# A change to a kernel

A Trainium2 kernel in raw Bass. Each change is traced through the code before it is run; then its result is given, and at the end why.

## The inputs

The reference program's inputs, by name, type and shape:

~~~text
x: float32 [128, 64, 128]
adj: float32 [64, 64]
L0_gnn_W1: float32 [128, 128]
L0_gnn_b1: float32 [128]
L0_gnn_W2: float32 [128, 128]
L0_gnn_b2: float32 [128]
L0_ffn_Wg: float32 [128, 8]
L0_ffn_bg: float32 [8]
L0_ffn_W1: float32 [8, 128, 512]
L0_ffn_b1: float32 [8, 512]
L0_ffn_W2: float32 [8, 512, 128]
L0_ffn_b2: float32 [8, 128]
L1_gnn_Wg0: float32 [128, 128]
L1_gnn_bg0: float32 [128]
L1_gnn_Wg1: float32 [128, 128]
L1_gnn_bg1: float32 [128]
L1_gnn_Wih: float32 [4, 512, 128]
L1_gnn_Whh: float32 [4, 512, 128]
L1_gnn_bih: float32 [4, 512]
L1_gnn_bhh: float32 [4, 512]
L1_ffn_W1: float32 [128, 512]
L1_ffn_b1: float32 [512]
L1_ffn_Wg: float32 [512, 8]
L1_ffn_bg: float32 [8]
L1_ffn_Wd: float32 [8, 512, 128]
L1_ffn_bd: float32 [8, 128]
~~~

## The kernel

This version passes the check below. Parts that the changes do not touch are left out, as marked.

~~~python
from contextlib import ExitStack
import concourse.bass as bass
from concourse import mybir
F32 = mybir.dt.float32
I32 = mybir.dt.int32
BF16 = mybir.dt.bfloat16
ALU = mybir.AluOpType
ACT = mybir.ActivationFunctionType
AX = mybir.AxisListType
ds = bass.ds
P = 128
N = 64
D = 128
B = 128
TILES = B * N // P
GT = 4
GROUPS = TILES // GT
GC = GT * P
HID = 512
C = HID // P
E = 8
EPS = 1e-5
# ... lines 23 to 28 stand in the diff
SLOTS1 = -(-((B * N + E * (P - 1)) // P * P) // SLOT_TILE) * SLOT_TILE
CONSTS = 11 + E
IROW = max(2 * REGION, P)
ROW = 2 * D + 1
NOWHERE = float(1 << 20)
BIAS_ROWS = SKIPS * GATES + E * C + C + 1
STEPS = N - 2
HALF = N // 2
SECT = 64
PASSES = 3
LEAVES = (0, 10, 20, 27, HALF)
RANGE, MARGIN = 2.002, 1e-3
# ... lines 41 to 47 stand in the diff
STRETCH = 4.0
NOW = STEPS // 2
EARLY = (PASSES - 1) * (len(LEAVES) - 2)
AT_ROOT = GROUPS - 1
DEPTH, BEHIND = 4, 4
Y_RING = 8
# ... lines 54 to 56 left out
class Chain:
    def __init__(self, eng, sem):
        self.eng, self.sem, self.n = eng, sem, 0
    def __call__(self, ins):
        ins.then_inc(self.sem, 1)
        self.n += 1
        self.eng.wait_ge(self.sem, self.n)
    def put(self, ins):
        ins.then_inc(self.sem, 1)
        self.n += 1
        return self.n
    def need(self, n):
        if n:
            self.eng.wait_ge(self.sem, n)
    def reset(self):
        if self.n:
# ... lines 73 to 82 stand in the diff
    for g in range(2 * turns + 3, last + 1):
        step(g, g % 2, g // 2)
def dot(dve, junk, a, b, out):
    return dve.tensor_tensor_reduce(out=junk, in0=a, in1=b, scale=1.0, scalar=0.0, op0=ALU.mult, op1=ALU.add,
                                    accum_out=out)
def spectrum(nc, k, sem, A, loads, x_tok):
    with ExitStack() as own:
        def sb(name, shape, dtype=F32):
            return own.enter_context(nc.sbuf_tensor("h_" + name, shape, dtype))
        def col(name, rows=P):
            return sb(name, [rows, 1])[:, :]
        pivot, minus = sb("pivot", [P, P]), sb("minus", [P, N])
        M = sb("M", [N, P])
# ... lines 96 to 98 left out
        half_B, root = sb("half_B", [P, N]), sb("root", [P, N])
        deg, scale, offd = sb("deg", [P, N]), sb("scale", [P, N]), sb("offd", [N, N])
# ... lines 101 to 111 left out
        both, upper_half, lower_half = (sb(n, [P, P], BF16) for n in ("both", "upper_half", "lower_half"))
        swap, below = sb("swap", [P, P]), sb("below", [P, P])
        diag2, coup2, need = sb("diag2", [P, HALF]), sb("coup2", [P, HALF]), sb("need", [P, N])
# ... lines 115 to 125 left out
        rows, rows2 = sb("rows", [BIAS_ROWS, P]), sb("rows2", [SKIPS * GATES, P])
        ps, ident, ones, BDU, BDUT, BDAT = k.ps, k.ident, k.ones, k.BDU, k.BDUT, k.BDAT
# ... lines 128 to 137 left out
        ch, s_load = k.ch, k.s_load
        block = own.enter_context(nc.Block())
# ... lines 140 to 197 left out
            def normalized(g, tiles):
                if g >= 2:
                    pool.wait_ge(s_tokens, g - 1)
                for j in range(tiles):
                    n = g * GT + j
                    last = pool.tensor_scalar(k.ZB[g % 2][:, j * P:(j + 1) * P], k.X[:, n, :], k.mean[:, n:n + 1],
                                              k.rstd[:, n:n + 1], ALU.subtract, ALU.mult)
                last.then_inc(s_z, 1)
# ... lines 206 to 295 left out
            def normalized(g):
                if g >= 2:
                    act.wait_ge(s_tokens, g - 1)
                for j in range(GT // 2, GT):
                    n = g * GT + j
                    last = act.activation(k.ZB[g % 2][:, j * P:(j + 1) * P], k.X[:, n, :], ACT.Identity,
                                          bias=k.vb[:, n:n + 1], scale=k.rstd[:, n:n + 1])
                last.then_inc(s_za, 1)
# ... lines 304 to 666 left out
def token_stats(dve, k, g, s_stats):
    for j in range(GT):
        last = dve.bn_stats(k.st6[:, ds(g * GT + j, 1), :].rearrange("p a s -> p (a s)"),
                            k.X[:, ds(g * GT + j, 1), :].rearrange("p a d -> p (a d)"))
    last.then_inc(s_stats, 1)
def norm_scale(dve, k, link, s_std, s_std_done):
    me, ve, mo, vo = k.st6[:, :, 1], k.st6[:, :, 2], k.st6[:, :, 4], k.st6[:, :, 5]
# ... lines 674 to 677 left out
    link(dve.scalar_tensor_tensor(out=k.va[:, :], in0=k.va[:, :], scalar=0.25, in1=k.vb[:, :],
                                  op0=ALU.mult, op1=ALU.add))
# ... lines 680 to 688 left out
def norm_root(act, k, s_std, s_std_done):
    act.wait_ge(s_std, 1)
    act.activation(k.rstd[:, :], k.va[:, :], ACT.Sqrt).then_inc(s_std_done, 1)
def normalize(dve, k, g, u, s_z):
    for j in range(GT):
        last = dve.tensor_scalar(k.ZB[u][:, j * P:(j + 1) * P],
                                 k.X[:, ds(g * GT + j, 1), :].rearrange("p a d -> p (a d)"),
                                 k.mean[:, ds(g * GT + j, 1)], k.rstd[:, ds(g * GT + j, 1)],
                                 ALU.subtract, ALU.mult)
    last.then_inc(s_z, 1)
def group_of(buf, g):
    return buf[:, ds(g * GT, GT), :]
def cols(BIG, g):
    return BIG[:, ds(g * GC, GC)]
def sequences(BIG, g):
    return BIG[:, :].rearrange("h (t b) -> h t b", b=B)[:, :, ds(g * (GC // N), GC // N)]
def layer_gnn0(nc, k, sem):
    s_stats, mixed, h_ready, dn_done, o_ready, back_done, added = (
        sem("a_" + n) for n in "stats mixed h dn o back added".split())
    MIX, DN, BACK = k.ps[0:2], k.ps[2:4], k.ps[4:6]
    with ExitStack() as own:
        O = [own.enter_context(nc.sbuf_tensor(f"a_O{u}", [P, GC], F32)) for u in range(2)]
        HT = [own.enter_context(nc.sbuf_tensor(f"a_H{u}", [P, GC], F32)) for u in range(2)]
        block = own.enter_context(nc.Block())
# ... lines 713 to 734 left out
        def _(act):
            for g in range(GROUPS):
                u = g % 2
                act.wait_ge(mixed, g + 1)
                if g >= 2:
                    act.wait_ge(dn_done, g - 1)
                act.activation(HT[u][:, :], MIX[u][:, :], ACT.Relu, bias=k.b_g0up[:, :]).then_inc(h_ready, 1)
# ... lines 742 to 767 left out
    link(dve.tensor_reduce(out=m, in_=scores, axis=AX.X, op=ALU.max))
# ... lines 769 to 771 left out
    link(dve.tensor_reduce(out=top, in_=t, axis=AX.X, op=ALU.max))
# ... lines 773 to 777 left out
    def step(g, u, r):
        if isinstance(g, int) and g == GROUPS:
            return
        sp.wait_ge(z_ready, g + 1)
        sp.dma_start(group_of(zt, g), k.ZB[u][:, :].rearrange("p (t d) -> p t d", d=D)).then_inc(kept[u], 16)
# ... lines 783 to 785 left out
def gate0(nc, k, sem, z):
    s_std, s_std_done = sem("b_std"), sem("b_std_done")
    z_ready, turned, turned_sb, logits, logits_sb, s_ex, s_exd = (
# ... lines 789 to 791 left out
    TR, GA = [k.ps[0], k.ps[1]], [k.ps[2], k.ps[3]]
    with ExitStack() as own:
        m1 = own.enter_context(nc.sbuf_tensor("b_m1", [P, TILES], F32))
        m2 = own.enter_context(nc.sbuf_tensor("b_m2", [P, TILES], F32))
        ex = own.enter_context(nc.sbuf_tensor("b_ex", [P, TILES], F32))
        tm = own.enter_context(nc.sbuf_tensor("b_tm", [P, TILES, E], F32))
        block = own.enter_context(nc.Block())
        @block.sync
        def _(sp):
            keep_normalized(sp, k, z, z_ready, kept)
        @block.vector
        def _(dve):
# ... lines 804 to 807 left out
            def step(g, u, r):
                first = isinstance(g, int) and g == 0
                v, before = 1 - u, r - 1 + u
                if not (isinstance(g, int) and g >= GROUPS - 1):
                    if not first:
                        dve.wait_ge(turned, g)
                        dve.wait_ge(kept[v], before * 16 + 16)
                    normalize(dve, k, g + 1, v, z_ready)
                if not first:
                    dve.wait_ge(logits, g)
                    dve.tensor_tensor(group_of(k.LG, g - 1),
                                      GA[v][:, 0:GT * E].rearrange("p (t e) -> p t e", e=E),
                                      k.b_gate0[:, None, :].to_broadcast([P, GT, E]), ALU.add).then_inc(logits_sb, 1)
# ... lines 821 to 833 left out
        def _(act):
            norm_root(act, k, s_std, s_std_done)
            def step(g, u, r):
                if isinstance(g, int) and g == GROUPS:
                    return
                act.wait_ge(turned, g + 1)
                if not (isinstance(g, int) and g < 2):
                    act.wait_ge(logits, g - 1)
                act.activation(k.ZS[u][:, :], TR[u][:, :], ACT.Copy).then_inc(turned_sb, 1)
            sweep(act, step)
            act.wait_ge(s_ex, 1)
            act.activation(ex[:, :], m2[:, :], ACT.Exp).then_inc(s_exd, 1)
        @block.tensor
        def _(pe):
            def step(g, u, r):
                first, end = isinstance(g, int) and g == 0, isinstance(g, int) and g == GROUPS
                v = 1 - u
                if not end:
                    pe.wait_ge(z_ready, g + 1)
                    if not (isinstance(g, int) and g < 2):
                        pe.wait_ge(turned_sb, g - 1)
                    for j in range(GT):
                        c = slice(j * P, (j + 1) * P)
                        last = pe.transpose(TR[u][:, c], k.ZB[u][:, c], k.ident[:, :])
                    last.then_inc(turned, 1)
                if not first:
                    pe.wait_ge(turned_sb, g)
                    if not (isinstance(g, int) and g < 3):
                        pe.wait_ge(logits_sb, g - 2)
                    for j in range(GT):
                        last = pe.matmul(GA[v][:, j * E:(j + 1) * E], k.ZS[v][:, j * P:(j + 1) * P],
                                         k.w_gate0[:, :], start=True, stop=True)
# ... lines 866 to 881 stand in the diff
            zt = rows_of_tiles(z)
            def step(g, u, r):
                if isinstance(g, int) and g == GROUPS:
                    return
                sp.wait_ge(z_ready, g + 1)
                sp.dma_start(group_of(zt, g)[:, :, 0:D], k.ZB[u][:, :].rearrange("p (t d) -> p t d", d=D)).then_inc(kept[u], 16)
                sp.dma_start(group_of(zt, g)[:, :, D:2 * D], group_of(k.X, g)).then_inc(s_x, 16)
            sweep(sp, step)
            for u in range(2):
                sp.wait_ge(kept[u], 16 * GROUPS // 2)
            sp.wait_ge(s_x, 16 * GROUPS)
# ... lines 893 to 901 stand in the diff
                first = isinstance(g, int) and g == 0
                v, before = 1 - u, r - 1 + u
                if not first:
                    dve.wait_ge(scores, g)
                    if not (isinstance(g, int) and g < 2):
                        dve.wait_ge(logits, g - 1)
                    dve.tensor_copy(sc[:, :], SC[:, :]).then_inc(scores_sb, 1)
                if not (isinstance(g, int) and g >= GROUPS - 1):
                    if not first:
# ... lines 911 to 921 stand in the diff
                              ALU.subtract).then_inc(s_ex, 1)
            dve.wait_ge(s_exd, 1)
            link(dve.tensor_reduce(out=m[:, :], in_=tm[:, :, :], axis=AX.X, op=ALU.add))
            link(dve.reciprocal(k.W1[:, :], m[:, :]))
# ... lines 926 to 959 stand in the diff
                    if not (isinstance(g, int) and g < 2):
                        pe.wait_ge(scores_sb, g - 1)
                    for c in range(C):
                        o = slice(c * P // C, (c + 1) * P // C)
                        last = pe.matmul(SC[o, :], k.w_gate1[:, c, :], H[v][:, c, :], start=True, stop=True)
                    last.then_inc(scores, 1)
                if not end:
                    pe.wait_ge(turned_sb, g + 1)
# ... lines 968 to 973 stand in the diff
                        pe.wait_ge(logits_sb, g - 1)
                    for j in range(GT):
# ... lines 976 to 982 stand in the diff
    n = len(choices)
    cols_, tiles = slots // P, slots // block
    most = B * N // block
    RANK, TOT, LIST, SEATS = k.ps[0], k.ps[1], k.ps[2], k.ps[3]
    s_kept, s_beside = sem(f"{tag}_kept"), sem(f"{tag}_beside")
    DEEP = 4
    with ExitStack() as own:
        def mine(name, shape, dtype=F32):
            return own.enter_context(nc.sbuf_tensor(f"{tag}_{name}", shape, dtype))
        M, tot, S, slot, prod = (mine(x, [P, E, TILES]) for x in ("M", "tot", "S", "slot", "prod"))
# ... lines 993 to 995 left out
        te, ef = mine("te", [1, tiles, E]), mine("ef", [1, tiles])
# ... lines 997 to 1006 left out
        def _(sp):
            if beside is not None:
                sp.dma_start(rows_of_tiles(beside)[:, :, 2 * D:2 * D + 1], k.W1[:, :, None],
                             allow_slow_non_contiguous=True).then_inc(s_beside, 16)
                sp.wait_ge(s_beside, 16)
# ... lines 1012 to 1075 left out
        def _(act):
            act.wait_ge(placed, 1)
            with act.Fori(0, TILES * n // DEEP) as i:
                for b in range(DEEP):
                    t, c = i * (DEEP // n) + b // n, b % n
                    act.wait_ge(oh_used, i * DEEP + (b + 1))
                    act.activation(above[b][:, :], k.irow[:, 0:P], ACT.Sign,
                                   bias=before_lo[c][:, ds(t, 1)]).then_inc(ab_ready, 1)
# ... lines 1084 to 1098 left out
def route_choices(nc, k, sem):
# ... lines 1100 to 1103 left out
    TOT, RANK, LIST, SEATS = k.ps[0:2], k.ps[2:4], k.ps[4], k.ps[5]
    DEEP = 4
    with ExitStack() as own:
        def mine(name, shape, dtype=F32):
            return own.enter_context(nc.sbuf_tensor(f"r_{name}", shape, dtype))
        M = mine("M", [P, n, E, TILES], BF16)
        S, slot, prod = (mine(x, [P, n, E, TILES]) for x in ("S", "slot", "prod"))
# ... lines 1111 to 1194 left out
        def _(act):
            act.wait_ge(placed, 1)
            with act.Fori(0, TILES * n // DEEP) as i:
                for b in range(DEEP):
                    t, c = i * (DEEP // n) + b // n, b % n
                    act.wait_ge(oh_used, i * DEEP + (b + 1))
                    act.activation(above[b][:, :], k.irow[:, 0:P], ACT.Sign,
                                   bias=before_lo[:, ds(t + c * TILES, 1)]).then_inc(ab_ready, 1)
# ... lines 1203 to 1225 left out
def experts_in(nc, k, sem, z, y):
    staged, w_ready, b_ready, turned, turned_sb, up, gelu, dn, y_ready, used = (
        sem("c_" + n) for n in "staged w b turned turned_sb up gelu dn y used".split())
    HALVES = SLOT_TILE // P
    z_in = [[sem(f"c_z{u}{h}") for h in range(HALVES)] for u in range(2)]
    ahead = [sem(f"c_ahead{n}") for n in range(2)]
    y_in = [sem(f"c_y{b}") for b in range(Y_RING)]
    stored = [sem(f"c_stored{u}") for u in range(2)]
    TR, UP, Y = k.ps[0:2], [k.ps[2:4], k.ps[4:6]], k.ps[6:8]
# ... lines 1235 to 1243 left out
        rows = mine("rows", [P, D], Y_RING)
        block = own.enter_context(nc.Block())
# ... lines 1246 to 1285 left out
        def _(sp):
            def step(t, u, r):
                if isinstance(t, int) and t == NT:
                    return
                sp.wait_ge(y_ready, t + 1)
                sp.dma_start(yt[:, ds(t * HALVES, HALVES), :], ys[u][:, :, :]).then_inc(stored[u], 16)
            sweep(sp, step, NT)
            for u in range(2):
                sp.wait_ge(stored[u], 16 * (NT // 2))
# ... lines 1295 to 1314 left out
            def combine(m, b, r):
                dve.wait_ge(y_in[b], r * 16)
                dve.scalar_tensor_tensor(out=x_rows[:, ds(m * D, D)], in0=rows[b][:, :], scalar=k.W1[:, ds(m, 1)],
                                         in1=x_rows[:, ds(m * D, D)], op0=ALU.mult, op1=ALU.add).then_inc(used, 1)
# ... lines 1319 to 1326 left out
            def step(s, j, q, staging, combining):
                u = j % 2
                known = isinstance(s, int)
                if not known or s < NT - 1:
                    early = known and s < 1
                    weights(s + 1, 1 - u, None if early else s * PER, None if early else s * PER)
                if staging and (not known or s + 2 < NT):
                    stage(s + 2, u)
                if combining:
                    for n in range(2):
                        combine(s * 2 + (n - 2 * COMBINE), 2 * j + n, q - COMBINE // 4 + 1)
                if not known or s > 0:
                    biased(s - 1, 1 - u, q * 2 + (j - 1) // 2 if j else q * 2 - 1)
# ... lines 1340 to 1360 left out
            def step(t, u, r, first):
                act.wait_ge(b_ready, t + 1)
                if not (isinstance(t, int) and t < 2):
                    act.wait_ge(dn, t - 1)
                for c in range(C):
                    if c % 2 == 0:
                        act.wait_ge(up, t * PER + (c + 2) * HALVES)
                    for h in range(HALVES):
                        o = c % 2 * SLOT_TILE + h * P
                        act.activation(H[u][:, c, h * P:(h + 1) * P], UP[u][c // 2][:, o:o + P], ACT.Gelu,
                                       bias=b1[u][h][:, c:c + 1]).then_inc(gelu, 1)
                if not (isinstance(t, int) and t == NT - 1):
                    turn_out(t + 1, 1 - u)
# ... lines 1374 to 1438 left out
def experts_out(nc, k, sem, z, out):
    turned, turned_sb, up, gelu, dn, biased, y_ready = (
        sem("g_" + n) for n in "turned turned_sb up gelu dn biased y".split())
    fetched = [sem(f"g_fetched{b}") for b in range(DEPTH)]
    placed = [sem(f"g_placed{b}") for b in range(DEPTH)]
    TR, UP, Y = k.ps[0:2], [k.ps[2:4], k.ps[4:6]], k.ps[6:8]
    NT, HALVES = SLOTS1 // SLOT_TILE, SLOT_TILE // P
    with ExitStack() as own:
# ... lines 1447 to 1450 left out
        ZT, H = mine("ZT", [P, SLOT_TILE], 2), mine("H", [P, C, SLOT_TILE], 2)
        block = own.enter_context(nc.Block())
# ... lines 1453 to 1511 left out
        def _(pe):
            w2 = k.w_dn1[:, :, :, :].rearrange("p e c d -> p (e c d)")
            def turn(t, b, r):
# ... lines 1515 to 1547 left out
def inverse_root(dve, link, k, v, out, bits, half, t):
    link(dve.tensor_scalar(bits.bitcast(I32), v.bitcast(I32), 1, None, ALU.logical_shift_right))
    link.put(dve.tensor_scalar(half, v, -0.5, None, ALU.mult))
    link(dve.tensor_scalar(out.bitcast(I32), bits.bitcast(I32), -1.0, SEED, ALU.mult, ALU.add))
    for _ in range(3):
        link(dve.tensor_tensor(t, out, half, ALU.mult))
        link(dve.tensor_tensor(t, t, out, ALU.mult))
        link(dve.scalar_tensor_tensor(out=out, in0=t, scalar=1.5, in1=out, op0=ALU.add, op1=ALU.mult))
def gnn1(nc, k, sem, y):
    (scaled, z_ready, mixed, mixed_sb, up, h_ready, dn, o_ready, mix2, h2, used, fed, gated, cell, tanh_c, hid) = (
        sem("d_" + n) for n in
        "scaled z mixed mixed_sb up h dn o mix2 h2 used fed gated cell tanhc hid".split())
    fetched = [sem(f"d_fetched{b}") for b in range(AHEAD)]
    MIX, UP, DN, MIX2, GATE = [k.ps[0], k.ps[7]], k.ps[1], k.ps[2], k.ps[3], k.ps[4:7]
    USED = [0, 2, 3]
    with ExitStack() as own:
        def pair(name):
            return [own.enter_context(nc.sbuf_tensor(f"d_{name}{u}", [P, GC], F32)) for u in range(2)]
        Y = [own.enter_context(nc.sbuf_tensor(f"d_Y{b}", [P, D], F32)) for b in range(AHEAD)]
        O, HT, HS, gi, gg, go, cs, tcs = (pair(n) for n in "O H HS gi gg go cs tc".split())
        gates = {0: gi, 2: gg, 3: go}
        bits, half, root = (own.enter_context(nc.sbuf_tensor(f"d_{n}", [P, GT], F32)) for n in ("bits", "half", "root"))
        block = own.enter_context(nc.Block())
        @block.gpsimd
        def _(pool):
            for n in range(TILES):
                b = n % AHEAD
                if n >= AHEAD:
                    pool.wait_ge(used, n + 1 - AHEAD)
                pool.indirect_dma_start(Y[b][:, :], None, y,
                                        bass.IndirectOffsetOnAxis(ap=k.seat[1][:, n:n + 1], axis=0)
                                        ).then_inc(fetched[b], 16)
        @block.vector
        def _(dve):
            link = Chain(dve, k.ch)
            tt_, ts_, stt = dve.tensor_tensor, dve.tensor_scalar, dve.scalar_tensor_tensor
            def combine(n):
                b = n % AHEAD
                dve.wait_ge(fetched[b], 16 * (n // AHEAD + 1))
                stt(out=k.X[:, n, :], in0=Y[b][:, :], scalar=k.W2[:, n:n + 1], in1=k.X[:, n, :],
                    op0=ALU.mult, op1=ALU.add).then_inc(used, 1)
# ... lines 1589 to 1610 stand in the diff
                if g >= 2:
                    dve.wait_ge(mix2, g - 1)
                tt_(O[u][:, :].rearrange("p (t d) -> p t d", d=D), DN[:, :].rearrange("p (t d) -> p t d", d=D),
# ... lines 1614 to 1688 stand in the diff
                u = g % 2
                if g < GROUPS:
                    pe.wait_ge(z_ready, g + 1)
                    if g >= 2:
                        pe.wait_ge(mixed_sb, g - 1)
                    for j in range(GT):
                        c = slice(j * P, (j + 1) * P)
                        last = pe.matmul(MIX[u][:, c], k.ZB[u][:, c], k.BDAT[:, :], start=True, stop=True)
                    last.then_inc(mixed, 1)
                if g >= 1:
# ... lines 1699 to 1701 left out
                    for j in range(GT):
                        c = slice(j * P, (j + 1) * P)
                        last = pe.matmul(MIX2[:, c], O[1 - u][:, c], k.BDAT[:, :], start=True, stop=True)
                    last.then_inc(mix2, 1)
                if g < GROUPS:
                    pe.wait_ge(mixed_sb, g + 1)
                    if g >= 1:
                        pe.wait_ge(h_ready, g)
                    pe.matmul(UP[:, :], k.w_g1[:, 0, :], k.ZS[u][:, :], start=True, stop=False)
                    pe.matmul(UP[:, :], k.b_g1a[:, :], k.adjsum[:, :], start=False, stop=True).then_inc(up, 1)
# ... lines 1712 to 1721 stand in the diff
                        pe.wait_ge(o_ready, g)
                    for j in range(GT):
                        c = slice(j * P, (j + 1) * P)
# ... lines 1725 to 1730 left out
def lstm(nc, k, sem):
    fed, gate, gated, cell, tanh_c, hid = (sem("e_" + n) for n in "fed gate gated cell tanhc hid".split())
    with ExitStack() as own:
        def own_sb(name):
            return [own.enter_context(nc.sbuf_tensor(f"e_{name}{u}", [P, GC], F32)) for u in range(2)]
        gi, gf, gg, go, cs, tcs, hs = (own_sb(n) for n in ("gi", "gf", "gg", "go", "cs", "tc", "hs"))
        tmp = own_sb("tmp")
        gates = [gi, gf, gg, go]
        block = own.enter_context(nc.Block())
# ... lines 1740 to 1747 left out
        def state(i, u, s, p, wide, lanes):
# ... lines 1749 to 1774 left out
        def _(act):
            act.sem_inc(gated, 2)
            fed_before = 0
            for p, wide, lanes, pairs, base in plan():
                per_pair = 2 * (GATES * p - 1)
                with act.Fori(0, pairs) as i:
                    at = 0
                    for s in range(p):
                        order = ORDER[1:] if s == 0 else ORDER
                        for u in range(2):
                            n = i * (2 * p) + (base + 2 * s + u)
                            act.wait_ge(hid, n + 1)
                            for j in order:
# ... lines 1788 to 1790 left out
                                last = act.activation(gates[j][u][:, 0:wide * lanes], k.ps[4 * u + j][:, 0:wide * lanes],
                                                      ACT.Tanh if j == 2 else ACT.Sigmoid,
                                                      bias=k.b_lstm[:, w:w + 1])
# ... lines 1794 to 1801 left out
        def _(dve):
# ... lines 1803 to 1805 left out
            for p, wide, lanes, pairs, base in plan():
                w = wide * lanes
                per_pair = 2 * (3 * p - 1)
                with dve.Fori(0, pairs) as i:
                    at = 0
                    for s in range(p):
                        for u in range(2):
                            n = i * (2 * p) + (base + 2 * s + u)
                            if s == 0:
                                at += 2
                                dve.wait_ge(gate, i * per_pair + (gates_before + at))
                                dve.tensor_tensor(cs[u][:, 0:w], gi[u][:, 0:w], gg[u][:, 0:w], ALU.mult).then_inc(cell, 1)
                            else:
                                at += 1
                                dve.wait_ge(gate, i * per_pair + (gates_before + at))
                                got_f = link.put(dve.tensor_tensor(cs[u][:, 0:w], gf[u][:, 0:w], cs[u][:, 0:w], ALU.mult))
                                at += 2
                                dve.wait_ge(gate, i * per_pair + (gates_before + at))
                                got_ig = link.put(dve.tensor_tensor(tmp[u][:, 0:w], gi[u][:, 0:w], gg[u][:, 0:w], ALU.mult))
                                link.need(got_ig)
                                dve.tensor_tensor(cs[u][:, 0:w], cs[u][:, 0:w], tmp[u][:, 0:w], ALU.add).then_inc(cell, 1)
                            dve.wait_ge(gated, n + 3)
                            dve.wait_ge(tanh_c, n + 1)
                            if s < p - 1:
                                dve.tensor_tensor(hs[u][:, 0:w], go[u][:, 0:w], tcs[u][:, 0:w], ALU.mult).then_inc(hid, 1)
                            else:
                                dve.tensor_tensor(state(i, u, p - 1, p, wide, lanes), view(go[u], wide, lanes),
                                                  view(tcs[u], wide, lanes), ALU.mult).then_inc(hid, 1)
                    link.reset()
# ... lines 1835 to 1881 stand in the diff
    with ExitStack() as ctx:
        def sb(name, shape, dtype=F32):
            return ctx.enter_context(nc.sbuf_tensor(name, shape, dtype))
        def sem(name):
            return ctx.enter_context(nc.semaphore(name))
        ps = [ctx.enter_context(nc.psum_tensor(f"ps{i}", [P, GC], F32)) for i in range(8)]
        X = sb("X", [P, TILES, D])
        BIG = sb("BIG", [P, B * N])
        k = Shared()
        k.ps, k.X, k.BIG = ps, X, BIG
# ... lines 1892 to 1899 left out
        k.w_ihT = sb("w_ihT", [P, SKIPS * GATES, P])
        k.w_hhT = sb("w_hhT", [P, SKIPS * GATES, P])
        k.bias_cols = sb("bias_cols", [P, BIAS_ROWS])
        k.b_lstm = k.bias_cols[:, 0:SKIPS * GATES]
# ... lines 1904 to 1913 left out
        k.ident = sb("ident", [P, P])
# ... lines 1915 to 1919 left out
        k.ga, k.gb, k.gm, k.gs = (sb(n, [P, GT]) for n in ("ga", "gb", "gm", "gs"))
# ... lines 1921 to 1934 left out
        k.st6 = sb("st6", [P, TILES, 6])
        k.mean, k.rstd, k.va, k.vb = (sb(n, [P, TILES]) for n in ("mean", "rstd", "va", "vb"))
        k.ZB = [sb(f"ZB{u}", [P, GC]) for u in range(2)]
        k.ZS = [sb(f"ZS{u}", [P, GC]) for u in range(2)]
        A = sb("A", [N, P])
        k.s_load, k.ch = sem("s_load"), sem("ch")
# ... lines 1941 to 1968 left out
        spectrum(nc, k, early_sem, A, {"adj": adj, "rows": rows_of, "raw": raw_of, "rest": rest}, x_tok)
# ... lines 1970 to 1974 left out
        layer_gnn0(nc, k, sem)
        gate0(nc, k, sem, z0)
        route_choices(nc, k, sem)
# ... lines 1978 to 1984 stand in the diff
_INS = ['x', 'adj', 'L0_gnn_W1', 'L0_gnn_b1', 'L0_gnn_W2', 'L0_gnn_b2', 'L0_ffn_Wg', 'L0_ffn_bg', 'L0_ffn_W1',
        'L0_ffn_b1', 'L0_ffn_W2', 'L0_ffn_b2', 'L1_gnn_Wg0', 'L1_gnn_bg0', 'L1_gnn_Wg1', 'L1_gnn_bg1', 'L1_gnn_Wih',
        'L1_gnn_Whh', 'L1_gnn_bih', 'L1_gnn_bhh', 'L1_ffn_W1', 'L1_ffn_b1', 'L1_ffn_Wg', 'L1_ffn_bg', 'L1_ffn_Wd',
# ... lines 1988 to 2006 left out
~~~

## The check

Each version is built for the chip and then run in the instruction-level simulator with its race detector on. The run must end, and the outputs must be finite and agree with the reference within bounds. A version can fail by a data race, a semaphore race, a deadlock, NaN or inf, wrong values, a read of memory that it has not written, or a refusal by the build. The simulator fills memory that was never written with NaN and refuses most reads of bytes that still belong to an earlier tile.

## Change 1, to the kernel above

~~~diff
--- before.py
+++ after.py
@@ -23,6 +23,7 @@
 SKIPS = 4
 GATES = 4
 FETCHES = GT
+PAIR = 2 * GT
 SLOT_TILE = 2 * P
 REGION = -(-((B * N + E * (P - 1)) // P) // 2) * 2
 SLOTS0 = 2 * REGION * P
@@ -41,7 +42,7 @@
 REACH = 3e-7
 CLOSE = 3e-5
 SEED = 1597463007.0
-AHEAD = 8
+AHEAD = 14
 TINY = 1e-30
 NUDGE = 1e-15
 HUGE = 1e12
@@ -73,10 +74,10 @@
             self.eng.wait_ge(self.sem, self.n)
             self.eng.sem_inc(self.sem, -self.n)
         self.n = 0
-def sweep(eng, step, last=GROUPS):
+def sweep(eng, step, last=GROUPS, tail=0):
     for g in range(3):
         step(g, g % 2, g // 2)
-    turns = (last - 4) // 2
+    turns = (last - 4 - tail) // 2
     with eng.Fori(0, turns) as i:
         step(i * 2 + 3, 1, i + 1)
         step(i * 2 + 4, 0, i + 2)
@@ -866,16 +867,20 @@
                     last.then_inc(logits, 1)
             sweep(pe, step)
 def gate1(nc, k, sem, z):
-    s_std, s_std_done, z_ready, turned, turned_sb, up, gelu, scores, scores_sb, logits, logits_sb, s_ex, s_exd, s_x = (
-        sem(f"j_{n}") for n in "std std_done z turned turned_sb up gelu scores scores_sb logits logits_sb ex exd x".split())
+    copied, lifted, added, s_sel, z_ready, turned, turned_sb, up, gelu, scores, scores_sb, logits, logits_sb, s_ex, s_exd, s_x = (
+        sem(f"j_{n}") for n in
+        "copied lifted added sel z turned turned_sb up gelu scores scores_sb logits logits_sb ex exd x".split())
     kept = [sem(f"j_kept{u}") for u in range(2)]
-    TR, UP, SC, GA = k.ps[0:2], k.ps[2:6], k.ps[6], k.ps[7]
+    TR, BACK, UP, SC, GA = k.ps[0], k.ps[1], k.ps[2:6], k.ps[6], k.ps[7]
     with ExitStack() as own:
         H = [own.enter_context(nc.sbuf_tensor(f"j_H{u}", [P, C, GC], F32)) for u in range(2)]
         sc = own.enter_context(nc.sbuf_tensor("j_sc", [P, GC], F32))
         sel = own.enter_context(nc.sbuf_tensor("j_sel", [P, E], F32))
         m = own.enter_context(nc.sbuf_tensor("j_m", [P, TILES], F32))
         tm = own.enter_context(nc.sbuf_tensor("j_tm", [P, TILES, E], F32))
+        S = own.enter_context(nc.sbuf_tensor("j_S", [P, GC], F32))
+        var, both, bits, half, root = (own.enter_context(nc.sbuf_tensor(f"j_{n}", [P, PAIR], F32))
+                                       for n in ("var", "both", "bits", "half", "root"))
         block = own.enter_context(nc.Block())
         @block.sync
         def _(sp):
@@ -893,9 +898,35 @@
         @block.vector
         def _(dve):
             link = Chain(dve, k.ch)
-            norm_scale(dve, k, link, s_std, s_std_done)
-            link(dve.tensor_reduce(out=sel[:, :], in_=k.ident[:, :].rearrange("p (c q) -> p q c", c=C)[:, 0:E, :],
-                                   axis=AX.X, op=ALU.add))
+            link.put(dve.tensor_reduce(out=sel[:, :], in_=k.ident[:, :].rearrange("p (c q) -> p q c", c=C)[:, 0:E, :],
+                                       axis=AX.X, op=ALU.add))
+            stt, tt_, ts_ = dve.scalar_tensor_tensor, dve.tensor_tensor, dve.tensor_scalar
+            def back(g):
+                dve.wait_ge(lifted, g + 1)
+                tt_(group_of(k.X, g), group_of(k.X, g), BACK[:, :].rearrange("p (t d) -> p t d", d=D), ALU.add).then_inc(added, 1)
+                dve.wait_ge(added, g + 1)
+                for j in range(GT):
+                    link.put(dve.bn_stats(k.st6[:, ds(g * GT + j, 1), :].rearrange("p a s -> p (a s)"),
+                                          k.X[:, ds(g * GT + j, 1), :].rearrange("p a d -> p (a d)")))
+            def scale(q):
+                r = ds(q * PAIR, PAIR)
+                me, ve, mo, vo = (k.st6[:, r, n] for n in (1, 2, 4, 5))
+                link.need(link.n)
+                got_even = link.put(tt_(var[:, :], me, mo, ALU.subtract))
+                got_both = link.put(tt_(both[:, :], ve, vo, ALU.add))
+                got_mean = link.put(tt_(k.mean[:, r], me, mo, ALU.add))
+                link.need(got_even)
+                got_even = link.put(tt_(var[:, :], var[:, :], var[:, :], ALU.mult))
+                link.need(got_both)
+                link.put(ts_(both[:, :], both[:, :], 1.0 / D, EPS, ALU.mult, ALU.add))
+                link.need(got_mean)
+                link(ts_(k.mean[:, r], k.mean[:, r], 0.5, None, ALU.mult))
+                link(stt(out=var[:, :], in0=var[:, :], scalar=0.25, in1=both[:, :], op0=ALU.mult, op1=ALU.add))
+                inverse_root(dve, link, k, var[:, :], k.rstd[:, r], bits[:, :], half[:, :], root[:, :])
+            for g in range(3):
+                back(g)
+                if g == 1:
+                    scale(0)
             link.reset()
             normalize(dve, k, 0, 0, z_ready)
             def step(g, u, r):
@@ -911,11 +942,16 @@
                         dve.wait_ge(turned, g)
                         dve.wait_ge(kept[v], before * 16 + 16)
                     normalize(dve, k, g + 1, v, z_ready)
+                if not (isinstance(g, int) and g >= GROUPS - 3):
+                    back(g + 3)
                 if not first:
                     dve.wait_ge(logits, g)
                     dve.tensor_tensor(group_of(k.LG, g - 1), GA[:, 0:GT * E].rearrange("p (t e) -> p t e", e=E),
                                       k.b_gate1[:, None, :].to_broadcast([P, GT, E]), ALU.add).then_inc(logits_sb, 1)
-            sweep(dve, step)
+                if u == 0 and not (isinstance(g, int) and g >= GROUPS - 2):
+                    scale(r + 1)
+                link.reset()
+            sweep(dve, step, tail=2)
             dve.wait_ge(logits_sb, GROUPS)
             pick_first(dve, link, k, k.LG[:, :, :], TILES, k.K1[:, :, :], m[:, :], tm[:, :, :])
             dve.tensor_tensor(k.LG[:, :, :], k.LG[:, :, :], m[:, :, None].to_broadcast([P, TILES, E]),
@@ -926,34 +962,52 @@
             link.reset()
         @block.scalar
         def _(act):
-            norm_root(act, k, s_std, s_std_done)
+            def turn_back(g):
+                if not (isinstance(g, int) and g < 1):
+                    act.wait_ge(lifted, g)
+                act.activation(S[:, :].rearrange("h (b t) -> h b t", t=N),
+                               sequences(k.BIG, g).rearrange("h t b -> h b t"), ACT.Copy).then_inc(copied, 1)
+            for g in range(3):
+                turn_back(g)
             def step(g, u, r):
                 if isinstance(g, int) and g == GROUPS:
                     return
                 act.wait_ge(turned, g + 1)
                 if not (isinstance(g, int) and g < 2):
                     act.wait_ge(up, (g - 1) * C)
-                act.activation(k.ZS[u][:, :], TR[u][:, :], ACT.Copy).then_inc(turned_sb, 1)
+                act.activation(k.ZS[u][:, :], TR[:, :], ACT.Copy).then_inc(turned_sb, 1)
+                if not (isinstance(g, int) and g >= GROUPS - 3):
+                    turn_back(g + 3)
                 for c in range(C):
                     act.wait_ge(up, g * C + (c + 1))
                     if c == 0 and not (isinstance(g, int) and g < 2):
                         act.wait_ge(scores, g - 1)
                     act.activation(H[u][:, c, :], UP[c][:, :], ACT.Gelu, bias=k.b_up1[:, c:c + 1]).then_inc(gelu, 1)
-            sweep(act, step)
+            sweep(act, step, tail=2)
             act.wait_ge(s_ex, 1)
             act.activation(tm[:, :, :], k.LG[:, :, :], ACT.Exp).then_inc(s_exd, 1)
         @block.tensor
         def _(pe):
+            def lift(g):
+                pe.wait_ge(copied, g + 1)
+                if not (isinstance(g, int) and g < 1):
+                    pe.wait_ge(added, g)
+                for j in range(GT):
+                    c = slice(j * P, (j + 1) * P)
+                    last = pe.transpose(BACK[:, c], S[:, c], k.ident[:, :])
+                last.then_inc(lifted, 1)
+            for g in range(3):
+                lift(g)
             def step(g, u, r):
                 first, end = isinstance(g, int) and g == 0, isinstance(g, int) and g == GROUPS
                 v = 1 - u
                 if not end:
                     pe.wait_ge(z_ready, g + 1)
-                    if not (isinstance(g, int) and g < 2):
-                        pe.wait_ge(turned_sb, g - 1)
+                    if not first:
+                        pe.wait_ge(turned_sb, g)
                     for j in range(GT):
                         c = slice(j * P, (j + 1) * P)
-                        last = pe.transpose(TR[u][:, c], k.ZB[u][:, c], k.ident[:, :])
+                        last = pe.transpose(TR[:, c], k.ZB[u][:, c], k.ident[:, :])
                     last.then_inc(turned, 1)
                 if not first:
                     pe.wait_ge(gelu, g * C)
@@ -968,6 +1022,8 @@
                     for c in range(C):
                         pe.matmul(UP[c][:, :], k.w_up1[:, c * P:(c + 1) * P], k.ZS[u][:, :],
                                   start=True, stop=True).then_inc(up, 1)
+                if not (isinstance(g, int) and g >= GROUPS - 3):
+                    lift(g + 3)
                 if not first:
                     pe.wait_ge(scores_sb, g)
                     if not (isinstance(g, int) and g < 2):
@@ -976,7 +1032,7 @@
                         last = pe.matmul(GA[:, j * E:(j + 1) * E], sc[:, j * P:(j + 1) * P], sel[:, :],
                                          start=True, stop=True)
                     last.then_inc(logits, 1)
-            sweep(pe, step)
+            sweep(pe, step, tail=2)
 def route(nc, k, sem, tag, choices, slots, block, beside=None):
     marks, counted, oh_ready, ab_ready, oh_used, listed, placed = (
         sem(f"{tag}_{n}") for n in "marks counted oh ab used listed placed".split())
@@ -1589,22 +1645,52 @@
             def stats(n):
                 dve.wait_ge(used, n + 1)
                 link.put(dve.bn_stats(k.st6[:, n, :], k.X[:, n, :]))
-            def scale(g):
+            def scale(g, beside, state):
+                def rows(j, make):
+                    if beside < GROUPS:
+                        make(beside * GT + j)
                 r = slice(g * GT, (g + 1) * GT)
                 me, ve, mo, vo = (k.st6[:, r, n] for n in (1, 2, 4, 5))
+                out, t, v = k.rstd[:, r], root[:, :], k.ga[:, :]
                 link.need(link.n)
-                got_even = link.put(tt_(k.ga[:, :], me, mo, ALU.subtract))
+                if g >= 1:
+                    dve.wait_ge(scaled, g)
+                got_even = link.put(tt_(v, me, mo, ALU.subtract))
                 got_both = link.put(tt_(k.gb[:, :], ve, vo, ALU.add))
                 link.put(tt_(k.gm[:, :], me, mo, ALU.add))
+                rows(0, combine)
                 link.need(got_both)
-                got_sum = link.put(ts_(k.gb[:, :], k.gb[:, :], 1.0 / D, EPS, ALU.mult, ALU.add))
+                got_both = link.put(ts_(k.gb[:, :], k.gb[:, :], 1.0 / D, EPS, ALU.mult, ALU.add))
                 link.need(got_even)
-                link(tt_(k.ga[:, :], k.ga[:, :], k.ga[:, :], ALU.mult))
-                link.need(got_sum)
-                link(stt(out=k.ga[:, :], in0=k.ga[:, :], scalar=0.25, in1=k.gb[:, :], op0=ALU.mult, op1=ALU.add))
-                inverse_root(dve, link, k, k.ga[:, :], k.rstd[:, r], bits[:, :], half[:, :], root[:, :])
-                stt(out=k.mean[:, r], in0=k.gm[:, :], scalar=-0.5, in1=k.rstd[:, r],
-                    op0=ALU.mult, op1=ALU.mult).then_inc(scaled, 1)
+                link.put(tt_(v, v, v, ALU.mult))
+                rows(1, combine)
+                link.need(got_both + 1)
+                got = link.put(stt(out=v, in0=v, scalar=0.25, in1=k.gb[:, :], op0=ALU.mult, op1=ALU.add))
+                rows(0, stats)
+                link.need(got)
+                got = link.put(ts_(bits[:, :].bitcast(I32), v.bitcast(I32), 1, None, ALU.logical_shift_right))
+                link.put(ts_(half[:, :], v, -0.5, None, ALU.mult))
+                rows(1, stats)
+                link.need(got)
+                got = link.put(ts_(out.bitcast(I32), bits[:, :].bitcast(I32), -1.0, SEED, ALU.mult, ALU.add))
+                rows(2, combine)
+                for turn in range(3):
+                    link.need(got)
+                    got = link.put(tt_(t, out, half[:, :], ALU.mult))
+                    if turn == 0:
+                        rows(3, combine)
+                    link.need(got)
+                    got = link.put(tt_(t, t, out, ALU.mult))
+                    if turn == 0:
+                        rows(2, stats)
+                    if turn == 1 and state >= 0:
+                        new_state(state)
+                    link.need(got)
+                    got = link.put(stt(out=out, in0=t, scalar=1.5, in1=out, op0=ALU.add, op1=ALU.mult))
+                    if turn == 0:
+                        rows(3, stats)
+                link.need(got)
+                stt(out=k.mean[:, r], in0=k.gm[:, :], scalar=-0.5, in1=out, op0=ALU.mult, op1=ALU.mult).then_inc(scaled, 1)
             def add_bias(g):
                 u = g % 2
                 dve.wait_ge(dn, g + 1)
@@ -1614,75 +1700,92 @@
                     k.b_g1b[:, None, :].to_broadcast([P, GT, D]), ALU.add).then_inc(o_ready, 1)
             def new_cell(g):
                 u = g % 2
-                dve.wait_ge(gated, g + 1)
+                dve.wait_ge(gated, g * 3 + 2)
                 if g >= 2:
                     dve.wait_ge(tanh_c, g - 1)
                 tt_(cs[u][:, :], gi[u][:, :], gg[u][:, :], ALU.mult).then_inc(cell, 1)
             def new_state(g):
                 u = g % 2
+                dve.wait_ge(gated, g * 3 + 3)
                 dve.wait_ge(tanh_c, g + 1)
                 tt_(sequences(k.BIG, g).rearrange("h t b -> h b t"), go[u][:, :].rearrange("h (b t) -> h b t", t=N),
                     tcs[u][:, :].rearrange("h (b t) -> h b t", t=N), ALU.mult).then_inc(hid, 1)
-            for g in range(GROUPS + 3):
+            for g in range(2):
                 for j in range(GT):
-                    if g < GROUPS:
-                        combine(g * GT + j)
-                        stats(g * GT + j)
-                    if j == 0 and g >= 3:
-                        new_state(g - 3)
-                if g < GROUPS:
-                    scale(g)
+                    combine(g * GT + j)
+                    stats(g * GT + j)
+                scale(g, GROUPS, -1)
+            for j in range(GT):
+                combine(2 * GT + j)
+                stats(2 * GT + j)
+            for g in range(GROUPS + 2):
                 if 1 <= g <= GROUPS:
                     add_bias(g - 1)
-                if 2 <= g <= GROUPS + 1:
+                if g >= 2:
                     new_cell(g - 2)
+                if g + 2 < GROUPS:
+                    scale(g + 2, g + 3, g - 2)
+                elif g >= 2:
+                    new_state(g - 2)
             link.reset()
             dve.wait_ge(hid, GROUPS)
         @block.scalar
         def _(act):
-            def normalized(g):
+            def normalized(g, tiles):
                 u = g % 2
                 act.wait_ge(scaled, g + 1)
-                if g >= 2:
-                    act.wait_ge(mixed, g - 1)
-                for j in range(GT):
+                for j in tiles:
                     n = g * GT + j
                     last = act.activation(k.ZB[u][:, j * P:(j + 1) * P], k.X[:, n, :], ACT.Identity,
                                           bias=k.mean[:, n:n + 1], scale=k.rstd[:, n:n + 1])
-                last.then_inc(z_ready, 1)
-            def gate(g):
-                u = g % 2
-                act.wait_ge(fed, g + 1)
+                if GT - 1 in tiles:
+                    last.then_inc(z_ready, 1)
+            def gate(g, n):
+                act.wait_ge(fed, g * 3 + n + 1)
+                j = USED[n]
+                act.activation(gates[j][g % 2][:, :], GATE[n][:, :], ACT.Tanh if j == 2 else ACT.Sigmoid,
+                               bias=k.b_lstm[:, j:j + 1]).then_inc(gated, 1)
+            def new_tanh(g):
+                act.wait_ge(cell, g + 1)
                 if g >= 2:
                     act.wait_ge(hid, g - 1)
-                for n, j in enumerate(USED):
-                    last = act.activation(gates[j][u][:, :], GATE[n][:, :], ACT.Tanh if j == 2 else ACT.Sigmoid,
-                                          bias=k.b_lstm[:, j:j + 1])
-                last.then_inc(gated, 1)
-            normalized(0)
-            for g in range(GROUPS + 1):
+                act.activation(tcs[g % 2][:, :], cs[g % 2][:, :], ACT.Tanh).then_inc(tanh_c, 1)
+            normalized(0, range(GT))
+            for g in range(GROUPS + 2):
                 u = g % 2
                 if g < GROUPS:
                     act.wait_ge(mixed, g + 1)
                     if g >= 2:
                         act.wait_ge(up, g - 1)
                     act.activation(k.ZS[u][:, :], MIX[u][:, :], ACT.Copy).then_inc(mixed_sb, 1)
-                if g >= 1:
+                if 1 <= g <= GROUPS:
                     act.wait_ge(mix2, g)
                     if g >= 3:
-                        act.wait_ge(fed, g - 2)
+                        act.wait_ge(fed, (g - 2) * 3)
                     act.activation(HS[1 - u][:, :], MIX2[:, :], ACT.Relu).then_inc(h2, 1)
+                if g == 0:
+                    normalized(1, range(GT))
+                if g >= 2:
+                    new_tanh(g - 2)
+                ahead = 1 <= g < GROUPS - 1
+                if ahead and g > 1:
+                    normalized(g + 1, range(2))
                 if g < GROUPS:
                     act.wait_ge(up, g + 1)
                     if g >= 2:
                         act.wait_ge(dn, g - 1)
                     act.activation(HT[u][:, :], UP[:, :], ACT.Relu).then_inc(h_ready, 1)
-                if g < GROUPS - 1:
-                    normalized(g + 1)
-                if g >= 1:
-                    gate(g - 1)
-                    act.wait_ge(cell, g)
-                    act.activation(tcs[1 - u][:, :], cs[1 - u][:, :], ACT.Tanh).then_inc(tanh_c, 1)
+                if 1 <= g <= GROUPS:
+                    if g >= 3:
+                        act.wait_ge(hid, g - 2)
+                    gate(g - 1, 0)
+                if ahead:
+                    normalized(g + 1, range(2 if g > 1 else 0, 3))
+                if 1 <= g <= GROUPS:
+                    gate(g - 1, 1)
+                    gate(g - 1, 2)
+                if ahead:
+                    normalized(g + 1, range(3, 4))
         @block.tensor
         def _(pe):
             for g in range(GROUPS + 1):
@@ -1712,10 +1815,9 @@
                 if g >= 1:
                     pe.wait_ge(h2, g)
                     if g >= 2:
-                        pe.wait_ge(gated, g - 1)
+                        pe.wait_ge(gated, (g - 1) * 3)
                     for n, j in enumerate(USED):
-                        last = pe.matmul(GATE[n][:, :], k.w_ihT[:, j, :], HS[1 - u][:, :], start=True, stop=True)
-                    last.then_inc(fed, 1)
+                        pe.matmul(GATE[n][:, :], k.w_ihT[:, j, :], HS[1 - u][:, :], start=True, stop=True).then_inc(fed, 1)
                 if g < GROUPS:
                     pe.wait_ge(h_ready, g + 1)
                     if g >= 1:
@@ -1835,47 +1937,6 @@
                 gates_before += pairs * per_pair
             total = base + 2 * pairs * p
             dve.wait_ge(hid, total + 2)
-def add_back(nc, k, sem):
-    copied, turned, added, s_stats = sem("f_copied"), sem("f_turned"), sem("f_added"), sem("f_stats")
-    with nc.Block() as block:
-        @block.scalar
-        def _(act):
-            def step(g, u, r):
-                if isinstance(g, int) and g == GROUPS:
-                    return
-                if not (isinstance(g, int) and g < 2):
-                    act.wait_ge(turned, g - 1)
-                act.activation(k.ZS[u][:, :].rearrange("h (b t) -> h b t", t=N),
-                               sequences(k.BIG, g).rearrange("h t b -> h b t"), ACT.Copy).then_inc(copied, 1)
-            sweep(act, step)
-        @block.tensor
-        def _(pe):
-            def step(g, u, r):
-                if isinstance(g, int) and g == GROUPS:
-                    return
-                pe.wait_ge(copied, g + 1)
-                if not (isinstance(g, int) and g < 2):
-                    pe.wait_ge(added, g - 1)
-                for j in range(GT):
-                    c = slice(j * P, (j + 1) * P)
-                    last = pe.transpose(k.ps[u][:, c], k.ZS[u][:, c], k.ident[:, :])
-                last.then_inc(turned, 1)
-            sweep(pe, step)
-        @block.vector
-        def _(dve):
-            def step(g, u, r):
-                if isinstance(g, int) and g == GROUPS:
-                    return
-                dve.wait_ge(turned, g + 1)
-                dve.tensor_tensor(group_of(k.X, g), group_of(k.X, g),
-                                  k.ps[u][:, :].rearrange("p (t d) -> p t d", d=D), ALU.add).then_inc(added, 1)
-                if not (isinstance(g, int) and g < 1):
-                    dve.wait_ge(added, g)
-                    token_stats(dve, k, g - 1, s_stats)
-            sweep(dve, step)
-            dve.wait_ge(added, GROUPS)
-            token_stats(dve, k, GROUPS - 1, s_stats)
-            dve.wait_ge(s_stats, GROUPS)
 def gnn_ffn_kernel(nc, x, adj, g0_W1, g0_b1, g0_W2, g0_b2, f0_Wg, f0_bg, f0_W1, f0_b1, f0_W2, f0_b2,
                    g1_W0, g1_b0, g1_W1, g1_b1, Wih, Whh, bih, bhh, f1_W1, f1_b1, f1_Wg, f1_bg, f1_Wd, f1_bd, out):
     x_tok = x.rearrange("b n d -> (b n) d").rearrange("(t p) d -> p t d", p=P)
@@ -1978,7 +2039,6 @@
         experts_in(nc, k, sem, z0, y0)
         gnn1(nc, k, sem, y0)
         lstm(nc, k, sem)
-        add_back(nc, k, sem)
         gate1(nc, k, sem, z1)
         route(nc, k, sem, "t", [k.K1], SLOTS1, P, z1)
         experts_out(nc, k, sem, z1, out.rearrange("b n d -> (b n) d"))
~~~

### Trace

1. Hunks in order.
 - Constants: `PAIR = 8` is new; `AHEAD` goes 8 to 14 (`d_fetched`, `Y` in gnn1).
 - `sweep`: new `tail`.
 - gate1 head: `TR` shrinks to ps0, `BACK` is ps1; new `S`, `var`, `both`, `bits`, `half`, `root`; semaphores `copied`, `lifted`, `added`, `s_sel`.
 - gate1 vector: `back`, `scale`, a per-step `link.reset()`. Scalar: `turn_back` on `BIG`. Tensor: `lift`, and a changed wait before `TR`.
 - gnn1 vector: `scale` interleaved with `combine`, `stats`, `new_state`; new loop order. Scalar: split `normalized`, `gate`, `new_tanh`. Tensor: `gated` and `fed` counted by three.
 - `add_back` and its call are removed.

2. Sweep. TILES = 64 and GROUPS = 16. With `tail=2`, turns = (16-4-2)//2 = 5; the loop makes g = 3..12, and the static rest is `range(13, 17)`. The guard `g >= GROUPS - 3` is 13, so no loop trip needs it. `back(g + 3)`, `turn_back` and `lift` each cover 0..2 first, then 3..15. Sync keeps tail 0 (loop 3..14), and its step has no lookahead. Every group occurs once.

3. Is gate1's statistic ready before `normalize`? `scale(0)` follows `back(1)`. Step g=0 (u=0, r=0) runs `back(3)`, then `scale(1)`, covering groups 2 and 3; step 1 normalizes group 2. Step 4 (i=0, r=2) runs `back(7)` and `scale(3)`, groups 6 and 7; step 5 normalizes 6. Step 12 (r=6) runs `back(15)` and `scale(7)`, groups 14 and 15; step 14 is stopped by `g >= GROUPS - 2`. All read in time.

4. Same-engine reads on VectorE. The Trainium skill's VectorE page says the drain does not make a same-engine read-after-write safe, so each needs a wait. `back` adds into X, waits `added, g + 1`, then takes `bn_stats`. `scale` opens with `link.need(link.n)`; from `scale(1)` on, stats of the earlier group were waited for by the previous `link.reset()`. `var` squared waits `got_even`; `both` waits `got_both`; the `link` on mean waits for everything put so far, so the `stt` sees both inputs. `inverse_root` waits at each dependent step, its `half` included. The closing link completes rstd before a later `normalize`.

5. Does the repeated reset race? `reset` waits for n, then subtracts it, on the only engine waiting on `ch`. Each step starts with `self.n` = 0, so counts traced once inside the loop hold on every trip. Steps 13, 15 and 16 put nothing and skip the reset; step 14 likewise. `sel` is now only put, but `scale(0)`'s first need waits for it before `z_ready` can rise, and TensorE reads `sel` after that.

6. S and BACK. ACT fills S for g after `lifted >= g`, meaning the previous transposes have read S. TensorE lifts g after `copied >= g+1` and `added >= g`, the latter meaning VectorE finished reading ps1. VectorE reads after `lifted >= g+1`. No two engines share ps1 at once. The add has one PSUM operand and two inputs, which is legal. TR on ps0: the transposes of g wait `turned_sb >= g`, ACT's read of g-1. ZS keeps its `up` guard.

7. Could gate1 deadlock? Middle trip g=5.
 - TensorE waits z_ready 6 (VectorE step 4) and turned_sb 5 (ACT step 4), transposes, then does scores, UP, and `lift(8)`: copied 9 from ACT step 5, added 8 from VectorE `back(7)` in step 4.
 - ACT step 5 `turn_back(8)` waits lifted 8, from TensorE step 4's `lift(7)`. That needed copied 8 (ACT step 4, before its gelu) and added 7 (VectorE step 3).
 - VectorE step 5 copies sc (scores 5, issued before `lift(8)`), normalizes 6, then `back(8)` waits lifted 9.
 - TensorE's logits need scores_sb 5, already issued by VectorE before `back(8)`.
 No cycle. At startup, ACT's three turns, the three lifts and the three backs form a chain that always advances.

8. X and its store. Sync reads X group g after `z_ready >= g+1`; `back(g)` finished earlier, and later backs touch other groups. The gate1 block follows the lstm block, so BIG is complete.

9. gnn1 `combine` order and fetches. Loop iteration g combines group g+3 within `scale(g+2)`, order 0,1,2,3; groups 0..2 come first. `used` therefore counts n in order, and `stats(n)` waits n+1. Pool reuses `Y[b]` after `used >= n-13`; the wait `16 * (n // 14 + 1)` matches. For n=14, b=0: used 1, fetched 32. One DMA per semaphore is in flight.

10. gnn1 `scale` dependencies. After gb is rescaled, `got_both` is its number, and v*v is the next put, so `need(got_both + 1)` is exact because combines do not use `ch`. `half` is put before `out`, whose number is waited for before t. Each Newton step waits `got`. `gm` of the last turn is still read by its mean instruction? `dve.wait_ge(scaled, g)` closes that overwrite. The final mean waits rstd.

11. gnn1 gates. A group makes three `fed` and three `gated`. `new_cell` waits `g*3+2` (gi, gg), `new_state` waits `g*3+3` (go). TensorE rewrites GATE for group g-1 after `(g-1)*3`, all of group g-2. HS reuse waits `(g-2)*3`, group g-3. Gate tiles: `hid >= g-2` is `new_state(g-3)`, the same buffer. tcs: hid g'-1 is the state of g'-2. ZB lost its `mixed, g - 1` wait; at step g ACT has already waited `mixed >= g+1`, past the needed g.

12. gnn1 deadlock? VectorE step g holds `new_state(g-2)` inside `scale(g+2)`. It waits tanh of g-2, from ACT step g. Before that ACT needs mixed g+1 (z_ready from ACT step g-1) and mix2 g (o_ready g, from `add_bias(g-1)` at the start of VectorE step g), then cell g-1, from `new_cell` before `scale`. For g=5: ACT's `normalized(6)` needs scaled 7, from VectorE step 4, which needs only tanh of group 2 from ACT step 4. `gate(4,0)` needs hid 3, also VectorE step 4. TensorE's fed for group 4 needs h2 from the same ACT step, earlier. The mix2 lines 1699-1701 are left out, but the visible waits leave no cycle. Last: ACT 17 does `new_tanh(15)`, VectorE 17 the cell and state.

13. Arithmetic and space. `(ve+vo)/D + EPS + 0.25*(me-mo)^2` is the variance, and gate1's mean is 0.5 times the sum, as `normalize` subtracts. The Y ring adds 3 KiB to gnn1 and gate1 gains about 2.2 KiB; the full total cannot be formed. Dynamic slices with `bitcast` and more register offsets in VectorE's loop rest on the builder.

14. Forecast. No fault was found. The riskiest access is TensorE's `lift` rewriting ps1 under VectorE's add, closed by `pe.wait_ge(added, g)`. What remains is a build refusal over space or dynamic operands, which no printed line supports. A pass is expected.

Verdict before the run: it passes the check (chance of passing: 84 in 100).

### Result

The version passed the check. It also gave the right result on a Trainium2 chip.

## Why change 1 passed

A near version failed with a data race:

~~~text
RaceCondition: Single-core race (core 0)
WRITE(gm) without proper synchronization with prior op READ(gm) which is DVE instruction #2670, but this WRITE is only synchronized with DVE instructions through #2669.
Prior Instruction I-11845 : DVE TensorScalarPtr wait:S[ch]>=70 out=[dt.float32@mean_set+8:[[64, 128], [1, 4]]] in=[dt.float32@gm_set:[[4, 128], [1, 4]], -0.5, dt.float32@rstd_set+8:[[64, 128], [1, 4]]] op0=AluOpType.mult reverse0=False op1=AluOpType.mult reverse1=False apply_transpose=False is_tensor_scalar_addr=False is_scalar_tensor_tensor=True is_tensor_tensor_scan=False negate_second_output=False  update:S[d_scaled]++1
[cut]
~~~

From that version to this one:

~~~diff
--- before.py
+++ after.py
@@ -1654,4 +1654,6 @@
                 out, t, v = k.rstd[:, r], root[:, :], k.ga[:, :]
                 link.need(link.n)
+                if g >= 1:
+                    dve.wait_ge(scaled, g)
                 got_even = link.put(tt_(v, me, mo, ALU.subtract))
                 got_both = link.put(tt_(k.gb[:, :], ve, vo, ALU.add))
~~~

The tightest spot is `gm` in gnn1. Its last reader, the `stt` that writes `k.mean[:, r]`, increments `scaled`, not `ch`, so `link.need(link.n)` at the head of the next `scale` does not cover it.

In the kernel before the change, the next group's `combine` and `stats` came after that `stt`. Waiting for those later VectorE counts on `ch` covered it too. Now, from `scale(2)` on, they are woven into `scale` ahead of the `stt`, and what follows it (`add_bias`, `new_cell`) adds nothing to `ch`. The line `dve.wait_ge(scaled, g)` restores the order before `gm` is written.

The near version lacks only that wait. Its message names the read with output `mean_set+8`, tile 8, so group 2, waiting `S[ch]>=70`. The count agrees: groups 0 and 1 put 22 each, group 2's statistics 4, `scale(2)` 18 plus 4 `stats`, together 70. The write is therefore likely the `gm` sum of `scale(3)`, synchronized through #2669 while the read is #2670.

The deciding rule, that a VectorE write needs proper synchronization with an earlier VectorE read of the same bytes, comes from the message. The Trainium skill's VectorE page states only the read-after-write case. Whether the missing wait harms a chip: not run.

The trace in hindsight. The forecast was right. Step 10 decided it: it asked about `gm` and closed it with `dve.wait_ge(scaled, g)`, the exact line the near version lacks. It did not say why the old order needed no such wait.

Step 12 is false in "which needs only tanh of group 2": `new_state(2)` also waits `gated` 9, and the `combine` calls inside `scale(6)` wait `fetched`. ACT issues that last gate in step 3, ahead of the tanh in step 4, so no cycle follows.

Step 12 also rested on left-out lines for mix2, and step 13 on the builder for dynamic `bitcast` operands and for space. The pass settles those doubts for this build. The other steps' numbers recount correctly.

To carry over. When instructions are interleaved into an earlier chain on VectorE, check each scratch tile whose last reader signals a different semaphore: the later counts that used to cover that read may now be issued before it.
